# A change to a kernel

A Trainium2 kernel in raw Bass. Each change is traced through the code before it is run; then its result is given, and at the end why.

## The inputs

From the reference program:

~~~python
kernel_name = 'mk_gnn_ffn_d2_gnn_r8_f85f87'
~~~

The reference program's inputs, by name, type and shape:

~~~text
x: float32 [6250, 256]
src: int32 [200000]
dst: int32 [200000]
L0_gnn_W: float32 [256, 8, 32]
L0_gnn_att_src: float32 [8, 32]
L0_gnn_att_dst: float32 [8, 32]
L0_gnn_bias: float32 [256]
L0_ffn_gamma: float32 [256]
L0_ffn_beta: float32 [256]
L0_ffn_Wr: float32 [256, 8]
L0_ffn_br: float32 [8]
L0_ffn_W1: float32 [8, 256, 512]
L0_ffn_b1: float32 [8, 512]
L0_ffn_W2: float32 [8, 512, 256]
L0_ffn_b2: float32 [8, 256]
L1_gnn_W_f: float32 [128, 256]
L1_gnn_W_b: float32 [128, 256]
L1_gnn_bias_param: float32 [256]
L1_ffn_gate_w: float32 [256, 8]
L1_ffn_gate_b: float32 [8]
L1_ffn_w1: float32 [8, 256, 1024]
L1_ffn_b1: float32 [8, 1024]
L1_ffn_w2: float32 [8, 1024, 256]
L1_ffn_b2: float32 [8, 256]
~~~

## The kernel

This version passes the check below. Parts that the changes do not touch are left out, as marked.

~~~python
from contextlib import ExitStack
import concourse.bass as bass
from concourse import mybir
F32 = mybir.dt.float32
BF16 = mybir.dt.bfloat16
I32 = mybir.dt.int32
ALU = mybir.AluOpType
ACT = mybir.ActivationFunctionType
AX = mybir.AxisListType
P = 128
EPS = 1e-5
NEG_BIG = -1.0e38
# ... lines 13 to 15 left out
STEPS = 8
TILES = STEPS * SUB
# ... lines 18 to 26 left out
class Shapes:
    def __init__(self, x, src, gat_W, w1, w2):
        self.N, self.D = x.shape
        self.E = src.shape[0]
        self.H = gat_W.shape[1]
# ... lines 32 to 46 left out
        self.BATCH = -(-(self.BLOCKS + self.NT) // STEPS)
        self.SG = -(-(self.BATCH * STEPS + STEPS) // P)
# ... lines 49 to 55 left out
class Core:
    def __init__(self, nc, ctx):
        self.nc, self.ctx = nc, ctx
        self.used = []
    def sem(self, name):
        self.used.append(self.nc.alloc_semaphore(name))
        return self.used[-1]
# ... lines 63 to 66 left out
    def sems(self, name, n):
        return [self.sem(f"{name}_{j}") for j in range(n)]
    def sb(self, ctx, name, shape, dt=F32):
        return ctx.enter_context(self.nc.sbuf_tensor(name, shape, dt))
    def ps(self, ctx, name, shape, dt=F32):
# ... lines 72 to 75 left out
    def __init__(self, eng, sem, start=0):
        self.eng, self.sem, self.n = eng, sem, start
# ... lines 78 to 85 left out
class RoundTable:
# ... lines 87 to 89 left out
    def fetch(self, i):
# ... lines 91 to 93 left out
        _, values = self.nc.values_load_multi_w_load_instructions(
            self.row[:, bass.ds(start + skip, n)], engines=(self.engine,), min_val=0, max_val=self.top,
# ... lines 96 to 98 left out
def staged(eng, steps, stages, depth, tables=()):
    def tick(i, j):
        for s, stage in stages:
            back, slot = (0, j - s) if j >= s else (1, j - s + depth)
            if not isinstance(i, int):
                stage(i - back, slot, i * depth + (j - s), False)
            elif 0 <= i * depth + j - s < steps:
                stage(i - back, slot, i * depth + j - s, i == back)
# ... lines 107 to 109 left out
    rounds = steps // depth
# ... lines 111 to 114 left out
    with eng.Fori(2, rounds) as i:
# ... lines 116 to 118 left out
    if any(lag for lag, _ in stages):
        fetch(rounds)
    for j in range(max(lag for lag, _ in stages)):
        tick(rounds, j)
# ... lines 123 to 126 left out
def setup(k, S, ins, C):
# ... lines 128 to 131 left out
    tr = k.sem("wfb_transposed")
    with ExitStack() as ctx:
# ... lines 134 to 141 left out
        def row(v):
            return v.rearrange("(a d) -> a d", a=1).partition_broadcast(P) if len(v.shape) == 1 else v
        loads = [
            *[(C.waug[:, t, 0:S.W - 1].rearrange("p (h c) -> p h c", c=S.HW)[:, :, 0:S.HD],
               ins["L0_gnn_W"][t * P:(t + 1) * P, :, :]) for t in range(2)],
            (att[:, 0, :], ins["L0_gnn_att_src"].rearrange("h d -> (h d)").partition_broadcast(P)),
            (att[:, 1, :], ins["L0_gnn_att_dst"].rearrange("h d -> (h d)").partition_broadcast(P)),
            (C.gat_bias[:, :], ins["L0_gnn_bias"].partition_broadcast(P)),
            (C.gamma[:, :], ins["L0_ffn_gamma"].partition_broadcast(P)),
            (C.beta[:, :], ins["L0_ffn_beta"].partition_broadcast(P)),
            (C.wr[:, :, :], ins["L0_ffn_Wr"].rearrange("(c p) n -> p c n", p=P)),
            (C.br[:, :], ins["L0_ffn_br"].partition_broadcast(P)),
            (wraw[:, 0, :], ins["L1_gnn_W_f"]),
            (wraw[:, 1, :], ins["L1_gnn_W_b"]),
            (C.gnn_bias[:, :], ins["L1_gnn_bias_param"].partition_broadcast(P)),
            (C.wg[:, :, :], ins["L1_ffn_gate_w"].rearrange("(c p) n -> p c n", p=P)),
            (C.bg[:, :], ins["L1_ffn_gate_b"].partition_broadcast(P)),
# ... lines 159 to 169 left out
        def _(dve):
# ... lines 171 to 176 left out
            c.mark(dve.tensor_copy(C.wiota[:, :], wi[:, :]))
            c.mark(dve.memset(C.ones[:, :], 1.0))
            c.mark(dve.memset(C.eps[:, :], EPS))
            c.mark(dve.memset(C.one[:, :], 1.0))
# ... lines 181 to 189 left out
            dve.wait_ge(tr, 1)
            c.link(dve.tensor_copy(C.wfb[:, :, :], pt[:, :, :].rearrange("p (c a) n -> p c (a n)", c=2)))
        @block.tensor
        def _(pe):
# ... lines 194 to 198 left out
            last.then_inc(tr, 1)
def project_nodes(k, S, C, tag, x_res, rhs, n_out, out_sb, xn_all=None, load_x=None, affine=None, zeroed=(), xn_rows=None):
# ... lines 201 to 214 left out
    with ExitStack() as ctx:
# ... lines 216 to 226 left out
        def tile_of(t, g, j):
            return t[:, bass.ds(g * GROUP + j, 1), :].rearrange("p a d -> p (a d)")
# ... lines 229 to 253 left out
        def _(dve):
            if load_x is not None:
                dve.wait_ge(xl, 1 + 16 * (S.NT // GROUP + 1))
            def group(g, first):
# ... lines 258 to 261 left out
                for j in range(GROUP):
                    dve.wait_ge(ln, at + (j + 1))
                    dve.nop(nofuse=True)
# ... lines 265 to 302 left out
        def _(act):
            def root(g):
# ... lines 305 to 307 left out
                else:
                    act.wait_ge(ln, g * ops + 2 * GROUP)
                    nc.scalar.activation(sd[:, :], mv[:, :, 1], ACT.Sqrt, bias=C.eps[:, 0:1]).then_inc(rt, 1)
# ... lines 311 to 380 left out
def edge_lists(k, S, ins, T):
# ... lines 382 to 391 left out
    with ExitStack() as ctx:
# ... lines 393 to 407 left out
        def cells(first, pitch, parts, groups):
            return bass.AP(tensor=dst.tensor, offset=first, ap=[[pitch, parts], [P * BLK, groups], [1, 1]])
# ... lines 410 to 443 left out
        def _(dve):
            c = Chain(dve, ch)
            def flat(t):
# ... lines 447 to 451 left out
            c.mark(dve.tensor_scalar(flat(hi_i), flat(si), P.bit_length() - 1, None, ALU.arith_shift_right))
            c.mark(dve.tensor_scalar(flat(sf), flat(si), float(S.ROWS - 1), None, ALU.min))
            c.mark(dve.tensor_copy(df[:, :, :], di[:, :, own]))
            dve.wait_ge(ch, 3)
            c.mark(dve.tensor_copy(hi[:, :], flat(hi_i)))
            c.mark(dve.scalar_tensor_tensor(out=lo[:, :], in0=flat(hi_i), scalar=-float(P), in1=flat(si),
                                            op0=ALU.mult, op1=ALU.add))
            c.mark(dve.scalar_tensor_tensor(out=flat(low), in0=flat(hi_i), scalar=-float(P), in1=flat(si),
# ... lines 460 to 462 left out
            dve.tensor_scalar(flat(fs), flat(fs), NEG_BIG, None, ALU.mult)
            c.mark(dve.tensor_scalar(flat(fe), flat(fe), NEG_BIG, None, ALU.mult))
class SourceCount:
    def __init__(self, k, S, C, T, ctx, out):
        self.S, self.C, self.T, self.out = S, C, T, out
# ... lines 468 to 484 left out
    def onehots(self, dve, t):
        if t >= 2:
            dve.wait_ge(self.cu, t - 1)
        at = slice(t * CH, (t + 1) * CH)
        for out, data, w in ((self.ohl, self.lo, P), (self.ohh, self.hi, self.S.NT)):
            shape = [P, CH // 2, w, 2]
            last = dve.tensor_tensor(out[:, t % 2, :, :, :],
                                     data[:, at].rearrange("p (u t) -> p u t", t=2).unsqueeze(2).to_broadcast(shape),
                                     self.io[:, 0:w, :].unsqueeze(1).to_broadcast(shape), ALU.is_equal)
        last.then_inc(self.co, 1)
# ... lines 495 to 503 left out
def edge_tables(k, S, C, ins, T):
    nc = k.nc
    NB, NJ, NQ, SG = S.BLOCKS, S.BATCHES, S.SUPER, S.SG
    GS = P // STEPS
# ... lines 508 to 518 left out
    sg = k.sems("step_rows_gathered", SG)
# ... lines 520 to 525 left out
    rg = k.sems("block_rows_gathered", NJ)
# ... lines 527 to 530 left out
    with ExitStack() as ctx:
        d0 = k.sb(ctx, "block_first", [1, NB], I32)
        d1 = k.sb(ctx, "block_last", [1, NB], I32)
        e0 = k.sb(ctx, "block_first_unit", [1, NB], I32)
        e1 = k.sb(ctx, "block_last_unit", [1, NB], I32)
        gf = k.sb(ctx, "group_first", [1, NB])
        gl_f = k.sb(ctx, "group_last", [1, NB])
        row = k.sb(ctx, "unit_rows", [1, 2, 2, NB])
        un = k.sb(ctx, "unit_counts", [1, NB])
        zero = k.sb(ctx, "unit_zero", [1, NB])
        wide = k.sb(ctx, "unit_rows_wide", [P, 2, 2, NB])
        cmp = k.sb(ctx, "unit_compare", [P, NB])
        junk = k.sb(ctx, "unit_junk", [P, NB])
# ... lines 544 to 548 left out
        sb = k.sb(ctx, "step_block", [P, SG])
# ... lines 550 to 578 left out
        half = -(-NB // 2)
        cuts = [(a, min(a + half, NB)) for a in (0, half)]
# ... lines 581 to 585 left out
        def _(sp):
            ends = dst[0:(NB - 1) * BLK].rearrange("(a b e) -> a b e", a=1, e=BLK)
            last = dst[(NB - 1) * BLK:S.E].rearrange("(a e) -> a e", a=1)
            sp.dma_start(d0[:, 0:NB - 1], ends[:, :, 0], allow_slow_non_contiguous=True).then_inc(ld, 16)
            sp.dma_start(d1[:, 0:NB - 1], ends[:, :, BLK - 1], allow_slow_non_contiguous=True).then_inc(ld, 16)
            sp.dma_start(d0[:, NB - 1:NB], last[:, 0:1]).then_inc(ld, 16)
            sp.dma_start(d1[:, NB - 1:NB], last[:, S.E - (NB - 1) * BLK - 1:]).then_inc(ld, 16)
# ... lines 593 to 597 left out
            for j in range(SG):
                sp.wait_ge(sd, j + 1)
                at = slice(j * P, (j + 1) * P)
                sp.dma_start(T.local[at, :], sl[:, j, :]).then_inc(sv, 16)
# ... lines 602 to 607 left out
                for m in range(GS):
                    for rows, own in ((T.idx, sx), (T.minus, sn)):
                        sp.dma_start(rows[j * GS + m, :, :],
                                     own[:, j, m * STEPS:(m + 1) * STEPS, :].rearrange("p k t -> p (k t)")).then_inc(xs, 16)
# ... lines 612 to 624 left out
        def _(pool):
# ... lines 626 to 629 left out
            for j in range(SG):
                pool.indirect_dma_start(
                    out=sr[:, j, :, :, :].rearrange("p a t e -> p (a t e)"), out_offset=None, in_=T.gat[:, :],
                    in_offset=bass.IndirectOffsetOnAxis(ap=sb_i[:, j:j + 1], axis=0)).then_inc(sg[j], 16)
            pool.wait_ge(bi, 1)
            for j in range(NJ):
                pool.indirect_dma_start(
                    out=vr[:, j, :, :].rearrange("p a e -> p (a e)"), out_offset=None, in_=T.gnn[:, :],
                    in_offset=bass.IndirectOffsetOnAxis(ap=bk_i[:, j:j + 1], axis=0)).then_inc(rg[j], 16)
        @block.vector
        def _(dve):
# ... lines 641 to 646 left out
            c.link(dve.tensor_scalar(rep[:, 1, :], C.wiota[0:UNITS, 0:1].to_broadcast([UNITS, P]), 0.0, None,
# ... lines 648 to 653 left out
            for m, shift in enumerate((P.bit_length() - 1, QUAD.bit_length() - 1)):
# ... lines 655 to 658 left out
                c.link(dve.tensor_tensor(row[:, m, 1, 0:NB - 1], gf[:, 1:NB], gl_f[:, 0:NB - 1], ALU.is_equal))
                c.mark(dve.tensor_scalar(un[:, 0:1], gl_f[:, 0:1], 1.0, None, ALU.add))
                c.link(dve.tensor_tensor(un[:, 1:NB], gl_f[:, 1:NB], gl_f[:, 0:NB - 1], ALU.subtract))
                c.link(dve.tensor_tensor(un[:, 1:NB], un[:, 1:NB], row[:, m, 1, 0:NB - 1], ALU.add))
                c.link(dve.tensor_tensor_scan(row[:, m, 0, :], zero[:, :], un[:, :], 0.0, ALU.add, ALU.add))
                dve.nop(nofuse=True).then_inc(rr, 1)
# ... lines 665 to 669 left out
            def place(m, groups, block_of, shared):
                for j in range(groups):
                    c.link(dve.tensor_scalar(cmp[:, :], wide[:, m, 0, :], kn[:, j:j + 1], 0.0, ALU.is_le, ALU.add,
                                             accum_out=block_of[:, j:j + 1]))
                    c.link(dve.tensor_tensor_reduce(out=junk[:, :], in0=cmp[:, :], in1=wide[:, m, 1, :], scale=1.0,
# ... lines 675 to 683 left out
            dve.nop(nofuse=True).then_inc(bs, 1)
# ... lines 685 to 690 left out
            dve.nop(nofuse=True).then_inc(bi, 1)
            count.table(dve)
            for j in range(SG):
# ... lines 694 to 700 left out
                for t in counted(j):
                    count.onehots(dve, t)
            for j in range(NJ):
                dve.wait_ge(rg[j], 16)
                dve.tensor_scalar(vr[:, j, 0, :], vr[:, j, 0, :], gc[:, j:j + 1], None, ALU.subtract).then_inc(cr, 1)
                for t in counted(SG + j):
                    count.onehots(dve, t)
# ... lines 708 to 765 left out
def gat_edges(k, S, C, T, acc):
    nc = k.nc
    H, HD, HW, W, NT = S.H, S.HD, S.HW, S.W, S.NT
    NB = S.BATCH
    RING = 4
    FEATS = W - 1
    TH = TILES * H
    PIECES = 3
    BANKS = 4
    PART = TILES // 4
    CHAIN = 9
    io = k.sem("gat_iota")
    cn = k.sem("gat_constants_ready")
    wt = k.sem("gat_windows_loaded")
# ... lines 780 to 789 stand in the diff
    vr = k.sem("gat_dst_terms_read")
    us = k.sem("gat_src_terms_packed")
    xt = k.sem("gat_src_terms_turned")
    ct = k.sem("gat_tile_totals_ready")
    cm = k.sem("gat_tile_totals_moved")
    cs = k.sem("gat_tile_carries_ready")
    ce = k.sem("gat_tile_carries_moved")
    mx = k.sem("gat_maxima_ready")
# ... lines 798 to 800 left out
    ms = k.sem("gat_messages_ready")
    rp = k.sem("gat_rescale_ready")
    rs = k.sem("gat_window_rescaled")
    sc = k.sem("gat_step_summed")
    ad = k.sem("gat_step_added")
    ch = k.sem("gat_exponent_chain")
    with ExitStack() as ctx:
        tab = k.sb(ctx, "gat_windows", [1, S.SG * P], I32)
# ... lines 809 to 817 stand in the diff
        tsel = k.sb(ctx, "gat_tile_select", [TH, TILES])
# ... lines 819 to 825 stand in the diff
        pp = k.sb(ctx, "gat_previous", [H, 1])
        car = k.sb(ctx, "gat_carries", [TH, 2])
        junk = k.sb(ctx, "gat_junk", [TH, 2, TILES])
        u = k.sb(ctx, "gat_src_terms", [P, TH])
        v = k.sb(ctx, "gat_dst_terms", [P, TILES, H])
        z = k.sb(ctx, "gat_sums", [P, 2 * TH + H])
        q = k.sb(ctx, "gat_exponents", [P, TH + H])
        f = k.sb(ctx, "gat_factors", [1, 2, H])
        pXM = k.ps(ctx, "gat_turned_ps", [P, 2, P])
        pX, pM = pXM[:, 0, :], pXM[:, 1, :]
        pW = k.ps(ctx, "gat_numerators_ps", [P, TILES, H])
        pV = k.ps(ctx, "gat_dst_terms_ps", [P, TILES, PIECES, H])
# ... lines 838 to 841 left out
        def until(eng, sem, value):
            if not isinstance(value, int) or value > 0:
                eng.wait_ge(sem, value)
        def rounds(eng, slot, tail):
            for n in range(RING):
                slot(n, 0, n)
            with eng.Fori(1, NB // RING) as i:
                for a in range(RING):
                    slot(i * RING + a, i, RING + a)
            for n in range(NB, NB + tail):
                slot(n, n // RING, n)
        def windows(engine, first, n):
            _, values = nc.values_load_multi_w_load_instructions(
                tab[0:1, bass.ds(first, n)], engines=(engine,), min_val=0, max_val=NT - 1,
                skip_runtime_bounds_check_because="the windows were clamped to their range when they were built")
            return values
# ... lines 858 to 865 stand in the diff
                sp.dma_start(idx[:, b, :], T.idx[bass.ds(n, 1), :, :].rearrange("a p t -> p (a t)")).then_inc(li[b], 16)
                if a >= RING:
                    sp.wait_ge(oc, n - (RING - 1))
                    sp.nop(nofuse=True)
                sp.dma_start(tgt[:, b, :], T.minus[bass.ds(n, 1), :, :].rearrange("a p t -> p (a t)")).then_inc(lk[b], 16)
                if a >= RING:
                    sp.wait_ge(mx, n - (RING - 1))
                    sp.nop(nofuse=True)
                rows = T.flags[bass.ds(n * TILES, TILES), :]
# ... lines 875 to 886 stand in the diff
            def slot(n, i, a):
                b = a % RING
                pool.wait_ge(li[b], i * 16 + 16)
                pool.nop(nofuse=True)
                if a >= RING:
                    pool.wait_ge(sc, n * STEPS - STEPS * (RING - 1))
                    pool.nop(nofuse=True)
                for t in range(TILES):
                    pool.indirect_dma_start(
                        out=g[:, b, t, :], out_offset=None, in_=T.h[:, :],
                        in_offset=bass.IndirectOffsetOnAxis(ap=idx[:, b, t:t + 1], axis=0)).then_inc(ga[b], 16)
# ... lines 898 to 904 stand in the diff
                nc.scalar.copy(u[:, :].rearrange("p (t h) -> p t h", h=H),
                               g[:, b, :, 0:FEATS].rearrange("p t (h c) -> p t h c", c=HW)[:, :, :, HD]).then_inc(us, 1)
            def numerators(k, a):
                b = a % RING
                act.wait_ge(eq, k + 1)
                nc.scalar.activation(pW[:, :, :].rearrange("p t h -> p (t h)"), q[:, 0:TH], ACT.Exp)
# ... lines 911 to 923 stand in the diff
                if a >= RING:
                    act.wait_ge(sc, n * STEPS - STEPS * (RING - 1))
                for t in range(TILES):
# ... lines 927 to 943 stand in the diff
            dve.wait_ge(io, 1)
            dve.tensor_copy(run[:, 0, 0:TILES], sel_i[:, :]).then_inc(cn, 1)
            dve.memset(cb[:, :, :, :], NEG_BIG).then_inc(cn, 1)
# ... lines 947 to 965 stand in the diff
                dve.wait_ge(xt, k + 1)
                dve.tensor_tensor_scan(run[:, 0, :], fl[:, b, 0, :], pX, NEG_BIG, ALU.add, ALU.max).then_inc(ch, 1)
                dve.tensor_tensor_scan(run[:, 1, ::-1], fl[:, b, 1, ::-1], pXM[:, 0, ::-1], NEG_BIG, ALU.add, ALU.max).then_inc(ch, 1)
                dve.wait_ge(ch, k * CHAIN + 2)
                dve.tensor_scalar(rhs[:, 0, :], tsel[:, :], run[:, 0, P - 1:P], None, ALU.mult)
                dve.tensor_scalar(rhs[:, 1, :], tsel[:, :], run[:, 1, 0:1], None, ALU.mult).then_inc(ct, 1)
            def carries(k, a):
                b, m = a % RING, a % 2
# ... lines 974 to 984 left out
            def maxima(k, a):
                b = a % RING
                dve.wait_ge(ce, k + 1)
                for n in range(2):
                    dve.tensor_tensor_reduce(out=junk[:, n, :], in0=pH[:, A_CAR + n * TILES:A_CAR + (n + 1) * TILES],
                                             in1=tsel[:, :], scale=1.0, scalar=0.0, op0=ALU.mult, op1=ALU.add,
                                             accum_out=car[:, n:n + 1]).then_inc(ch, 1)
                dve.wait_ge(ch, k * CHAIN + 4)
                dve.tensor_tensor_scan(run[:, 0, :], fl[:, b, 0, :], pX, car[:, 0:1], ALU.add, ALU.max).then_inc(ch, 1)
                dve.wait_ge(ch, k * CHAIN + 5)
                dve.tensor_tensor_scan(run[:, 1, ::-1], fl[:, b, 1, ::-1], run[:, 0, ::-1], car[:, 1:2],
                                       ALU.add, ALU.max).then_inc(mx, 1)
            def exponents(k, a):
                dve.wait_ge(pv, k + 1)
                dve.tensor_reduce(v[:, :, :], pV[:, :, :, :].rearrange("p t s h -> p t h s"), AX.X, ALU.add).then_inc(vr, 1)
# ... lines 1000 to 1008 left out
                until(dve, ex, k)
# ... lines 1010 to 1019 left out
            def window(w):
                return acc[:, bass.ds(w, 1), :].rearrange("p a c -> p (a c)")
            def rescale(j, w):
                dve.wait_ge(rp, j + 1)
                until(dve, ad, j * STEPS)
# ... lines 1025 to 1027 left out
            def add(j, s, w):
                dve.wait_ge(sc, j * STEPS + (s + 1))
                if s:
                    dve.wait_ge(ad, j * STEPS + s)
# ... lines 1032 to 1034 left out
            def slot(n, i, a):
                chain, now, tail = 1 <= a <= NB, 2 <= a <= NB + 1, 3 <= a <= NB + 2
                h = STEPS // 2
                if now and tail:
                    w = windows(mybir.EngineType.DVE, (n - 3) * STEPS + h, STEPS)
                elif now:
                    w = [None] * h + list(windows(mybir.EngineType.DVE, (n - 2) * STEPS, h))
                elif tail:
                    w = windows(mybir.EngineType.DVE, (n - 3) * STEPS + h, h)
# ... lines 1044 to 1063 left out
                        add(n - 2, s, w[h + s])
                if now:
                    messages(n - 2, a - 2, 3)
                if chain:
                    exponents(n - 1, a - 1)
                if now:
                    for s in (2, 3):
                        add(n - 2, s, w[h + s])
# ... lines 1072 to 1080 stand in the diff
                pe.wait_ge(oc, j + 1)
                until(pe, rs, j)
                out = pH[:, A_RES:A_RES + FEATS].rearrange("p (h c) -> p h c", c=HW)
                first = o[0:1, a % RING, 0, :]
                pe.matmul(out, first, f[:, a % 2, :].unsqueeze(2).to_broadcast([1, H, HW]), start=True, stop=False)
                pe.matmul(out, first, minus[:, :].rearrange("p (h c) -> p h c", c=HW), start=False, stop=True).then_inc(rp, 1)
            def turn_terms(k):
                pe.wait_ge(us, k + 1)
                until(pe, mx, k)
                until(pe, eq, k)
# ... lines 1091 to 1095 left out
            def move_carries(k, a):
                pe.wait_ge(cs, k + 1)
                until(pe, eq, k)
                for n in range(2):
                    pe.matmul(pH[:, A_CAR + n * TILES:A_CAR + (n + 1) * TILES], eselT[:, :],
                              cb[:, a % 2, n, n:n + TILES], start=True, stop=True)
                pe.transpose(pH[0:1, A_PREV:A_PREV + H], pp[:, :], C.ident[0:H, 0:H]).then_inc(ce, 1)
            def turn_maxima(k):
                pe.wait_ge(mx, k + 1)
                pe.transpose(pM, run[:, 1, :], C.ident[:, :]).then_inc(mt, 1)
            def scatter(j, a, s):
                b = a % RING
                if s % 2 == 0:
                    pe.wait_ge(ms, j * 4 + (s // 2 + 1))
                if s == 0:
                    pe.wait_ge(oc, j + 1)
                until(pe, ad, j * STEPS + (s + 1 - BANKS))
                for t in range(SUB):
# ... lines 1114 to 1124 stand in the diff
            def slot(n, i, a):
                chain, now, tail = 1 <= a <= NB, 2 <= a <= NB + 1, 3 <= a <= NB + 2
                h = STEPS // 2
                if a < NB:
                    w = windows(mybir.EngineType.PE, n * STEPS, STEPS)
                if now:
                    factors(n - 2, a - 2)
                if chain:
# ... lines 1133 to 1137 left out
                    move_totals(n - 1)
                if now:
                    for s in (0, 1):
                        scatter(n - 2, a - 2, s)
                if chain:
                    move_carries(n - 1, a - 1)
                    turn_maxima(n - 1)
                if now:
# ... lines 1146 to 1152 stand in the diff
            rounds(pe, slot, 3)
def gat_finish(k, S, C, acc, x_res, x_dram):
    nc = k.nc
    NT, H, HD, HW, D = S.NT, S.H, S.HD, S.HW, S.D
    NG = NT // GROUP
    FEATS = S.W - 1
    xm = k.sem("residual_pad_clear")
    xl = k.sems("residual_x_loaded", 2)
# ... lines 1161 to 1167 left out
        last = NG - 1
# ... lines 1169 to 1203 left out
def zero_fill(eng, bufs, zf, sem):
    n = 0
    for buf in bufs:
        flat = buf.rearrange("(p r) d -> p (r d)", p=P)
        for at in range(0, flat.shape[1], ZCOLS):
            w = min(ZCOLS, flat.shape[1] - at)
            eng.dma_start(flat[:, at:at + w], zf[:, 0:w]).then_inc(sem, 16)
            n += 16
    return n
def gnn_split(k, S, C, T, z, x_res, zb3):
# ... lines 1214 to 1221 left out
    zs = k.sems("zf_pieces_stored", 2)
# ... lines 1223 to 1290 left out
def gnn_dense(k, S, C, T, z, x_res, zb3, acc):
    nc = k.nc
    NT, NQ, NC = S.NT, S.SUPER, PAIRS
# ... lines 1294 to 1304 left out
    cl = k.sems("codes_loaded", SLOTS)
# ... lines 1306 to 1315 left out
    zg = k.sems("front_rows_gathered", 2)
    with ExitStack() as ctx:
# ... lines 1318 to 1332 left out
        py = k.ps(ctx, "back_ps", [P, 512])
# ... lines 1334 to 1336 left out
        def until(eng, sem, value):
            if not isinstance(value, int) or value > 0:
                eng.wait_ge(sem, value)
        def supersteps(eng, slot, tail):
            for q in range(BODY):
                slot(q, 0, q)
            with eng.Fori(1, NQ // BODY) as i:
                for a in range(BODY):
                    slot(i * BODY + a, i, BODY + a)
            for q in range(NQ // BODY * BODY, NQ + tail):
                slot(q, q // BODY, q)
# ... lines 1348 to 1351 left out
        def _(sp):
# ... lines 1353 to 1357 left out
            def turn(q):
                sp.wait_ge(ae, NC * (q + 1))
                if q:
                    sp.wait_ge(te, 16 * q)
                if q >= SLOTS:
                    sp.wait_ge(yf, CHUNKS * ((q - SLOTS) // 2 + 1))
                sp.dma_start_transpose(AV[:, q % SLOTS, :].rearrange("p (h n) -> p h n", h=NT),
                                       AT[:, q % 2, :, :].rearrange("p h v -> p (h v)")).then_inc(te, 16)
            for q in range(SLOTS - 1):
                load(q)
            for q in range(NQ):
                if q + SLOTS - 1 < NQ:
                    load(q + SLOTS - 1)
                turn(q)
        @block.gpsimd
        def _(pool):
            pool.iota(i2_i[:, :], pattern=[[1, 2 * P]], base=0, channel_multiplier=0).then_inc(io, 1)
            pool.iota(pat_i[:, :, :], pattern=[[1, NT], [NT, QUAD]], base=0, channel_multiplier=0).then_inc(io, 1)
            for s in range(NQ):
# ... lines 1377 to 1379 left out
                pool.indirect_dma_start(
                    out=zfv[:, s % SLOTS, :], out_offset=None, in_=T.zf3[:, :],
                    in_offset=bass.IndirectOffsetOnAxis(ap=C.vnode[:, s:s + 1], axis=0)).then_inc(zg[r % 2], 16)
        @block.vector
        def _(dve):
# ... lines 1385 to 1392 left out
            def onehots(q, r, k, c):
                n = c // DUO % SLOTS
                if c == 0:
                    dve.wait_ge(cl[k % SLOTS], r * 16 + 16)
                until(dve, bu, q * NC + (c + DUO - DUO * SLOTS))
                at = slice(2 * HITS * c, 2 * HITS * (c + DUO))
                for out, table, w, a in ((ol, io_b, P, 1), (oj, pat, CW, 0)):
                    shape = [P, QUADS, w, HITS]
                    last = dve.tensor_tensor(out[:, n, :, :, :],
                                             ct[:, k % SLOTS, a, at].rearrange("p (u t) -> p u t", t=HITS).unsqueeze(2)
                                             .to_broadcast(shape),
                                             table[:, :, :].unsqueeze(1).to_broadcast(shape), ALU.is_equal)
                last.then_inc(oh, 1)
            def add_front(q, k, c):
# ... lines 1407 to 1410 left out
                until(dve, ya, f - (CHUNKS - 1) if k >= 5 else 0)
                dve.tensor_tensor(yfT[:, at:at + CN], yfT[:, at:at + CN], pf[:, n, 0:CN], ALU.add).then_inc(ya, 1)
            def sum_back(q, k):
                n = (k - 1) % 2
                dve.wait_ge(yb, q)
                until(dve, mg, q - 2)
                dve.tensor_scalar(mrg[:, n, :], i2[:, :], C.vlocal[:, bass.ds(q - 1, 1)], None, ALU.is_equal)
                dve.tensor_reduce(ybv[:, n, :], py[:, 0:3 * P].rearrange("p (s f) -> p f s", s=3), AX.X,
                                  ALU.add).then_inc(yr, 1)
            def add_back(q, k):
                w = dve.value_load(C.swin[0:1, bass.ds(q - 2, 1)], min_val=0, max_val=NT - 1)
                dve.wait_ge(mg, q - 1)
                until(dve, md, q - 2)
                rows = acc[:, bass.ds(w, 2), :].rearrange("p a f -> p (a f)")
# ... lines 1425 to 1432 left out
            def slot(q, r, k):
                for c in range(NC):
                    if k < NQ and c % DUO == 0:
                        onehots(q, r, k, c)
# ... lines 1437 to 1440 left out
            supersteps(dve, slot, 4)
        @block.scalar
        def _(act):
            act.wait_ge(io, 7)
            def slot(q, r, k):
# ... lines 1446 to 1453 left out
            supersteps(act, slot, 0)
        @block.tensor
        def _(pe):
            pe.wait_ge(io, 7)
            def build(q, k, c):
# ... lines 1459 to 1461 left out
                until(pe, ae, q * NC + (c - 1))
# ... lines 1463 to 1467 left out
            def back(q, k, g):
                if g == 0:
                    pe.wait_ge(ae, q * NC)
                    until(pe, yr, q - 1)
# ... lines 1472 to 1477 left out
            def merge(q, k):
                pe.wait_ge(yr, q - 1)
                until(pe, md, q - 2)
# ... lines 1481 to 1484 left out
            def front(q, r, k, c):
# ... lines 1486 to 1490 left out
                until(pe, ya, q * HALF + ((c - 1) // 2 - 3 * HALF - 1))
# ... lines 1492 to 1497 left out
            def slot(q, r, k):
# ... lines 1499 to 1507 left out
            supersteps(pe, slot, 3)
def gnn_finish(k, S, C, T, z, acc, x_res):
# ... lines 1510 to 1513 left out
    xl = k.sems("residual_loaded", NT // GROUP)
# ... lines 1515 to 1561 left out
def route(k, S, C, tag, tok, logits, bias, choices, n_exp, capacity, src_of, dst_of, weight, gtab):
    nc = k.nc
    NT, X = S.NT, n_exp
# ... lines 1565 to 1574 left out
    RING = 4
    with ExitStack() as ctx:
        lg = k.sb(ctx, f"{tag}_logits", [P, NT, X])
        t0 = k.sb(ctx, f"{tag}_t0", [P, NT, X])
        pv = k.sb(ctx, f"{tag}_pv", [P, NT, X])
# ... lines 1580 to 1602 left out
        ot = k.sb(ctx, f"{tag}_onehot_tile", [P, RING, tiles])
# ... lines 1604 to 1616 left out
        def _(dve):
            c = Chain(dve, ch)
            tt, ts = dve.tensor_tensor, dve.tensor_scalar
            c.link(tt(lg[:, :, :], logits[:, :, :], over(bias[:, :]), ALU.add))
            c.link(dve.memset(zero[:, :], 0.0))
            c.link(ts(valid[:, :], C.wiota[:, :], float(S.N) - 0.5, None, ALU.is_lt))
# ... lines 1623 to 1629 left out
            if choices == 2:
                first_of(lg, mx[:, 0, :], mk[:, 0, :, :])
                c.link(dve.tensor_copy(pv[:, :, :], lg[:, :, :]))
                c.link(ts(t0[:, :, :], mk[:, 0, :, :], 2.0 * NEG_BIG, None, ALU.mult))
                c.link(tt(pv[:, :, :], pv[:, :, :], t0[:, :, :], ALU.add))
                c.link(dve.tensor_reduce(mx[:, 1, :], pv[:, :, :], AX.X, ALU.max))
                first_of(pv, mx[:, 1, :], mk[:, 1, :, :])
                c.link(tt(dd[:, :], mx[:, 1, :], mx[:, 0, :], ALU.subtract))
                dve.nop(nofuse=True).then_inc(ex, 1)
# ... lines 1639 to 1643 left out
            else:
                c.link(tt(pv[:, :, :], lg[:, :, :], wide(mx[:, 0, :]), ALU.subtract))
                dve.nop(nofuse=True).then_inc(ex, 1)
# ... lines 1647 to 1649 left out
                c.link(tt(pv[:, :, :], pos[:, :, :], wide(dd[:, :]), ALU.mult))
                c.link(dve.tensor_reduce(mx[:, 0, :], pv[:, :, :], AX.X, ALU.max))
                first_of(pv, mx[:, 0, :], mk[:, 0, :, :])
# ... lines 1653 to 1655 left out
            dve.nop(nofuse=True).then_inc(mr, 1)
# ... lines 1657 to 1677 left out
            for n in range(choices):
# ... lines 1679 to 1698 left out
                c.link(ts(own[:, n, :], C.wiota[:, :], float(n * S.ROWS + 1), None, ALU.add))
            for m in range(choices * NT):
# ... lines 1701 to 1704 left out
                ts(ot[:, m % RING, :], C.iota[:, 0:tiles], hi[:, n, i:i + 1], own[:, n, i:i + 1],
# ... lines 1706 to 1709 left out
            c.link(ts(spare[:, :], C.iota[:, 0:tiles], float(P), C.wiota[:, 0:1], ALU.mult, ALU.add))
# ... lines 1711 to 1718 left out
        def _(act):
# ... lines 1720 to 1722 left out
            else:
                nc.scalar.activation(pos[:, :, :], pv[:, :, :], ACT.Exp).then_inc(eo, 1)
        @block.tensor
        def _(pe):
            pe.wait_ge(mr, 1)
            flat = both[:, :, :].rearrange("p n x -> p (n x)")
            pe.matmul(pk[:, 0:NT * X], C.upper[:, :], flat, start=True, stop=True)
            pe.matmul(pt[:, 0:NT * X], C.ones[:, :], flat, start=True, stop=True).then_inc(rk, 1)
            for m in range(choices * NT):
                pe.wait_ge(oh, m + 1)
                pe.matmul(pi[:, :], ol[:, m % RING, :], ot[:, m % RING, :], start=m == 0,
                          stop=m == choices * NT - 1).then_inc(ou, 1)
def experts(k, S, C, tag, tok, groups, F, func, xn, y, src_of, dst_of, w1, b1, w2, b2, expert_of):
# ... lines 1736 to 1739 left out
    wl = k.sems(f"{tag}_weights_loaded", 2)
    xl = k.sems(f"{tag}_rows_loaded", 2)
# ... lines 1742 to 1747 left out
    ys = k.sems(f"{tag}_out_stored", 2)
    with ExitStack() as ctx:
# ... lines 1750 to 1759 left out
        py = k.ps(ctx, f"{tag}_out_ps", [P, 2, 512])
        block = ctx.enter_context(nc.Block())
        @block.sync
        def _(sp):
            def load(i, b, t, first):
                e = expert_of(sp, t)
                if not first:
                    sp.wait_ge(yc, (t - 1) * Q)
                    sp.nop(nofuse=True)
                sp.dma_start(w1s[:, b, :, :], w1[bass.ds(e, 1), :, :].rearrange("a (c p) f -> p (a c) f", p=P)).then_inc(wl[b], 16)
                sp.dma_start(b1s[:, b, :], b1[bass.ds(e, 1), :].rearrange("a (p c) -> p (a c)", p=P)).then_inc(wl[b], 16)
                sp.dma_start(w2s[:, b, :, :], w2[bass.ds(e, 1), :, :].rearrange("a (p c) d -> p (a c) d", p=P)).then_inc(wl[b], 16)
                sp.dma_start(b2s[:, b, :], b2[bass.ds(e, 1), :].rearrange("a d -> (a d)").partition_broadcast(P)).then_inc(wl[b], 16)
            staged(sp, groups, [(0, load)], 2)
        @block.gpsimd
        def _(pool):
            def take(t):
                if t >= 2:
                    pool.wait_ge(tp, 2 * (t - 1))
                for q in range(Q):
                    pool.indirect_dma_start(
                        out=xr[:, t % 2, q, :], out_offset=None, in_=xn[:, :],
                        in_offset=bass.IndirectOffsetOnAxis(ap=src_of[:, t * Q + q:t * Q + q + 1], axis=0)).then_inc(xl[t % 2], 16)
            def put(t):
                pool.wait_ge(yc, (t + 1) * Q)
                for q in range(Q):
                    pool.indirect_dma_start(
                        out=y[:, :], out_offset=bass.IndirectOffsetOnAxis(ap=dst_of[:, t * Q + q:t * Q + q + 1], axis=0),
# ... lines 1788 to 1796 left out
        def _(pe):
            def turn(i, b, t, first):
                pe.wait_ge(xl[b], i * (16 * Q) + 16 * Q)
                if not (first and b == 0):
                    pe.wait_ge(tc, t * 2)
                for c in range(2):
                    for q in range(Q):
                        last = pe.transpose(px[:, c, q * P:(q + 1) * P], xr[:, b, q, c * P:(c + 1) * P], C.ident[:, :])
                    last.then_inc(tp, 1)
# ... lines 1806 to 1824 left out
            staged(pe, groups, [(1, hidden), (0, turn), (1, outs)], 2)
        @block.scalar
        def _(act):
            def hidden(i, b, t, first):
                for f in range(FC):
# ... lines 1830 to 1832 left out
                    nc.scalar.activation(hT[:, f, :], ph[:, f % 2, 0:tok], func, bias=b1s[:, b, f:f + 1]).then_inc(hc, 1)
# ... lines 1834 to 1849 left out
def combine(k, S, tag, choices, weight, rows, x_res, guard, out):
# ... lines 1851 to 1853 left out
    gt = k.sems(f"{tag}_rows_taken", parts)
# ... lines 1855 to 1858 left out
    with ExitStack() as ctx:
# ... lines 1860 to 1894 left out
        def _(act):
            for g in range(parts):
                act.wait_ge(gt[g], 16 * choices)
                for n in range(choices):
                    for i in range(g * GROUP, (g + 1) * GROUP):
                        last = nc.scalar.activation(y[:, n, i, :], y[:, n, i, :], ACT.Copy, scale=weight[:, n, i:i + 1])
# ... lines 1901 to 1925 left out
def gnn_moe_kernel(nc, ins, out):
    S = Shapes(ins["x"], ins["src"], ins["L0_gnn_W"], ins["L0_ffn_W1"], ins["L1_ffn_w1"])
    NT, D, H = S.NT, S.D, S.H
    with ExitStack() as top:
        k = Core(nc, top)
        C, T = Namespace(), Namespace()
        C.ident = k.sb(top, "ident", [P, P])
        C.ones = k.sb(top, "ones", [P, P])
        C.iota = k.sb(top, "iota", [P, P])
        C.upper = k.sb(top, "upper", [P, P])
        C.lower = k.sb(top, "lower", [P, P])
        C.wiota = k.sb(top, "wiota", [P, NT])
        C.eps = k.sb(top, "eps", [P, 1])
        C.one = k.sb(top, "one", [P, 1])
        C.waug = k.sb(top, "w_aug", [P, 2, D + 2 * H])
        C.wfb = k.sb(top, "w_fb", [P, 2, D])
        C.wr = k.sb(top, "w_router", [P, 2, S.NX1])
        C.wg = k.sb(top, "w_gate", [P, 2, S.NX2])
        C.br = k.sb(top, "b_router", [P, S.NX1])
        C.bg = k.sb(top, "b_gate", [P, S.NX2])
        C.gat_bias = k.sb(top, "gat_bias", [P, D])
        C.gnn_bias = k.sb(top, "gnn_bias", [P, D])
        C.gamma = k.sb(top, "gamma", [P, D])
        C.beta = k.sb(top, "beta", [P, D])
        C.in_deg = k.sb(top, "in_deg", [P, NT])
        C.out_deg = k.sb(top, "out_deg", [P, NT])
        C.dinv = k.sb(top, "inv_root_degrees", [P, 2, NT])
        C.vnode = k.sb(top, "vrow_nodes", [P, S.SUPER], I32)
        C.vlocal = k.sb(top, "vrow_local", [P, S.SUPER])
        C.swin = k.sb(top, "super_window", [1, S.SUPER], I32)
        T.h = k.dram("h_rows", [NT * P, S.W])
        T.x = k.dram("residual_rows", [NT * P, D])
        T.zf3 = k.dram("zf_piece_rows", [NT * P, 3 * P], BF16)
        T.gnn = k.dram("gnn_block_rows", [S.BG * P, 2 * BLK])
        T.gat = k.dram("gat_block_rows", [S.BG * P, 4 * BLK])
        T.idx = k.dram("gat_batch_sources", [S.SG * P // STEPS, P, TILES], I32)
        T.minus = k.dram("gat_batch_minus_targets", [S.SG * P // STEPS, P, TILES])
        T.local = k.dram("gat_step_targets", [S.SG * P, BLK], BF16)
        T.flags = k.dram("gat_tile_flags", [S.SG * P * SUB, 2 * P])
        T.least = k.dram("gat_tile_least", [2, S.SG * P * SUB])
        T.window = k.dram("gat_step_windows", [S.SG * P], I32)
        T.hi = k.dram("source_his", [P, S.BG * BLK], BF16)
        T.lo = k.dram("source_los", [P, S.BG * BLK], BF16)
        T.group = k.dram("unit_groups", [S.BATCHES * P])
        T.codes = k.dram("unit_codes", [S.BATCHES * P // UNITS, P, 4 * UNITS], BF16)
        T.xn = k.dram("normal_rows", [S.ROWS, D])
        T.y1 = k.dram("moe1_rows_out", [2 * S.ROWS + S.G1 * TOK1, D])
        T.y2 = k.dram("moe2_rows_out", [S.ROWS + S.G2 * TOK2, D])
# ... lines 1974 to 1990 left out
        def moe(tag, tok, rhs, bias, choices, X, capacity, affine, groups, F, func, y, w, guard, store):
            with ExitStack() as ctx:
# ... lines 1993 to 1996 left out
                with ExitStack() as inner:
# ... lines 1998 to 2000 left out
                    route(k, S, C, tag, tok, logits, bias, choices, X, capacity, src_of, dst_of, weight, gtab)
                per = groups // X
                if capacity is None:
                    def expert_of(eng, t):
                        return eng.value_load(gtab[0:1, bass.ds(t, 1)], min_val=0, max_val=X - 1)
# ... lines 2006 to 2022 left out
        moe("moe2", TOK2, C.wg, C.bg, 1, S.NX2, S.CAP, None, S.G2, S.F2, ACT.Relu, T.y2,
# ... lines 2024 to 2043 left out
~~~

## The check

Each version is built for the chip and then run in the instruction-level simulator with its race detector on. The run must end, and the outputs must be finite and agree with the reference within bounds. A version can fail by a data race, a semaphore race, a deadlock, NaN or inf, wrong values, a read of memory that it has not written, or a refusal by the build. The simulator fills memory that was never written with NaN and refuses most reads of bytes that still belong to an earlier tile. The race detector takes semaphore waits and drains, with what follows from them, as order. Queue order serves between TensorE's matmuls and transposes, except in the row-tile case below; on another engine it does not order a compute instruction's write after an earlier compute instruction's read, whatever the distance. It also counts as data races, when nothing orders them, two engines on one PSUM bank and 32-partition quadrant, reads included; two matmuls from different row tiles of one tiling mode into one bank and quadrant; and two Pool instructions in which different Q7 cores both read or both write the same 16 partitions, the cores being counted from each operand's start partition. A wait on an engine's compute instruction covers its earlier compute instructions. Most reads of SBUF or PSUM bytes last written under another tensor's name are refused, padding included.

## Change 1, to the kernel above

~~~diff
--- before.py
+++ after.py
@@ -780,10 +780,9 @@
     li = k.sems("gat_sources_loaded", RING)
     lk = k.sems("gat_minus_targets_loaded", RING)
     lg = k.sems("gat_flags_loaded", RING)
-    lt = k.sems("gat_targets_loaded", 2)
     ga = k.sems("gat_rows_gathered", RING)
-    ot = k.sem("gat_onehot_T_ready")
-    ab = k.sem("gat_distances_ready")
+    ot = k.sem("gat_onehot_bf_ready")
+    tr = k.sem("gat_onehot_turned")
     od = k.sem("gat_onehot_distances_ready")
     oc = k.sem("gat_onehot_ready")
     pv = k.sem("gat_dst_terms_ready")
@@ -809,9 +808,9 @@
         idx = k.sb(ctx, "gat_sources", [P, RING, TILES], I32)
         fl = k.sb(ctx, "gat_flags", [TH, RING, 2, P])
         lst = k.sb(ctx, "gat_least", [H, RING, 2, TILES])
-        loc = k.sb(ctx, "gat_targets", [P, 2, TILES * P], BF16)
+        ob = k.sb(ctx, "gat_onehot_bf", [P, TILES, P], BF16)
         g = k.sb(ctx, "gat_rows", [P, RING, TILES, W])
-        oT = k.sb(ctx, "gat_onehot_T", [P, TILES, P], BF16)
+        oT = k.sb(ctx, "gat_onehot_T", [P, 2, TILES, P], BF16)
         o = k.sb(ctx, "gat_onehot", [P, RING, TILES, P])
         tgt = k.sb(ctx, "gat_minus_targets", [P, RING, TILES])
         sel_i = k.sb(ctx, "gat_select_int", [P, TILES], I32)
@@ -819,7 +818,6 @@
         esel = k.sb(ctx, "gat_head_select", [TH, H])
         eselT = k.sb(ctx, "gat_head_select_T", [H, TH])
         minus = k.sb(ctx, "gat_minus_one", [1, FEATS])
-        nodes = k.sb(ctx, "gat_minus_node", [P, 1])
         run = k.sb(ctx, "gat_running", [TH, 2, P])
         rhs = k.sb(ctx, "gat_tile_totals", [TH, 2, TILES])
         cb = k.sb(ctx, "gat_tile_carries", [H, 2, 2, TILES + 1])
@@ -858,8 +856,17 @@
         @block.sync
         def _(sp):
             sp.dma_start(tab[:, :], T.window.rearrange("(b k) -> b k", b=1)).then_inc(wt, 16)
+            def turn(n, a):
+                sp.wait_ge(ot, n + 1)
+                sp.nop(nofuse=True)
+                until(sp, pv, n - 1)
+                sp.nop(nofuse=True)
+                sp.dma_start_transpose(oT[:, a % 2, :, :], ob[:, :, :].rearrange("p t n -> p (t n)")).then_inc(tr, 16)
             def slot(n, i, a):
                 b = a % RING
+                if a >= NB:
+                    turn(n - 1, a - 1)
+                    return
                 if a >= RING:
                     sp.wait_ge(ga[b], i * (16 * TILES))
                     sp.nop(nofuse=True)
@@ -875,12 +882,10 @@
                 sp.dma_start(fl[:, b, :, :].rearrange("p a e -> p (a e)"), rows.unsqueeze(1).to_broadcast([TILES, H, 2 * P]))\
                   .then_inc(lg[b], 16)
                 sp.dma_start(lst[:, b, :, :], T.least[:, bass.ds(n * TILES, TILES)].partition_broadcast(H)).then_inc(lg[b], 16)
-                if a >= 2:
-                    sp.wait_ge(ot, n - 1)
+                if a >= 1:
+                    turn(n - 1, a - 1)
                     sp.nop(nofuse=True)
-                sp.dma_start(loc[:, b % 2, :], T.local[bass.ds(n * STEPS, STEPS), :].rearrange("k e -> (k e)").partition_broadcast(P))\
-                  .then_inc(lt[b % 2], 16)
-            rounds(sp, slot, 0)
+            rounds(sp, slot, 1)
         @block.gpsimd
         def _(pool):
             pool.iota(sel_i[:, :], pattern=[[H, TILES]], base=0, channel_multiplier=-1).then_inc(io, 1)
@@ -898,7 +903,7 @@
             rounds(pool, slot, 0)
         @block.scalar
         def _(act):
-            act.wait_ge(cn, 7)
+            act.wait_ge(cn, 6)
             def src_terms(k, i, a):
                 b = a % RING
                 act.wait_ge(ga[b], i * (16 * TILES) + 16 * TILES)
@@ -911,13 +916,6 @@
                 nc.scalar.activation(g[:, b, :, 0:FEATS].rearrange("p t (h c) -> p t h c", c=HW)[:, :, :, HD],
                                      q[:, 0:TH].rearrange("p (t h) -> p t h", h=H), ACT.Exp)
                 nc.scalar.activation(f[:, a % 2, :], q[0:1, TH:TH + H], ACT.Exp).then_inc(ex, 1)
-            def turned_onehots(n, i, a):
-                act.wait_ge(lt[a % 2], (i * 2 + a % RING // 2) * 16 + 16)
-                until(act, pv, n)
-                flat = oT[:, :, :].rearrange("p t e -> p (t e)")
-                nc.scalar.activation(loc[:, a % 2, :], loc[:, a % 2, :], ACT.Abs, bias=nodes[:, 0:1]).then_inc(ab, 1)
-                act.wait_ge(ab, n + 1)
-                nc.scalar.activation(flat, loc[:, a % 2, :], ACT.Relu, bias=C.one[:, 0:1], scale=-1.0).then_inc(ot, 1)
             def onehots(n, i, a):
                 b = a % RING
                 act.wait_ge(lk[b], i * 16 + 16)
@@ -927,17 +925,18 @@
                     last = nc.scalar.activation(o[:, b, t, :], C.iota[:, :], ACT.Abs, bias=tgt[:, b, t:t + 1])
                 last.then_inc(od, 1)
                 act.wait_ge(od, n + 1)
+                until(act, tr, n * 16)
                 flat = o[:, b, :, :].rearrange("p t e -> p (t e)")
+                nc.scalar.activation(ob[:, :, :].rearrange("p t n -> p (t n)"), flat, ACT.Relu, bias=C.one[:, 0:1],
+                                     scale=-1.0).then_inc(ot, 1)
                 nc.scalar.activation(flat, flat, ACT.Relu, bias=C.one[:, 0:1], scale=-1.0).then_inc(oc, 1)
             def slot(n, i, a):
                 if 1 <= a <= NB:
                     src_terms(n - 1, i - (1 if a % RING == 0 else 0), a - 1)
                 if a < NB:
-                    turned_onehots(n, i, a)
+                    onehots(n, i, a)
                 if 1 <= a <= NB:
                     numerators(n - 1, a - 1)
-                if a < NB:
-                    onehots(n, i, a)
             rounds(act, slot, 1)
         @block.vector
         def _(dve):
@@ -947,19 +946,18 @@
             dve.memset(z[:, :], 0.0).then_inc(cn, 1)
             dve.memset(q[:, :], 0.0).then_inc(cn, 1)
             dve.memset(minus[:, :], -1.0).then_inc(cn, 1)
-            dve.tensor_scalar(nodes[:, :], C.wiota[:, 0:1], -1.0, None, ALU.mult).then_inc(cn, 1)
             dve.memset(acc[:, :, :], 0.0).then_inc(cn, 1)
-            dve.wait_ge(cn, 7)
+            dve.wait_ge(cn, 6)
             dve.tensor_scalar(tsel[:, :], run[:, 0, 0:TILES], 0.0, None, ALU.is_le).then_inc(cn, 1)
             dve.tensor_scalar(run[:, 1, 0:TILES], run[:, 0, 0:TILES], -float(H), None, ALU.is_gt).then_inc(cn, 1)
+            dve.wait_ge(cn, 8)
+            dve.tensor_tensor(tsel[:, :], tsel[:, :], run[:, 1, 0:TILES], ALU.mult).then_inc(cn, 1)
             dve.wait_ge(cn, 9)
-            dve.tensor_tensor(tsel[:, :], tsel[:, :], run[:, 1, 0:TILES], ALU.mult).then_inc(cn, 1)
-            dve.wait_ge(cn, 10)
             dve.tensor_reduce(esel[:, :], C.ident[:, :].rearrange("p (t h) -> p h t", h=H), AX.X, ALU.add).then_inc(cn, 1)
             dve.wait_ge(wt, 16)
+            dve.wait_ge(cn, 11)
+            dve.tensor_copy(eselT[:, :], pXM[0:H, 0, :]).then_inc(cn, 1)
             dve.wait_ge(cn, 12)
-            dve.tensor_copy(eselT[:, :], pXM[0:H, 0, :]).then_inc(cn, 1)
-            dve.wait_ge(cn, 13)
             def totals(k, i, a):
                 b = a % RING
                 dve.wait_ge(lg[b], i * 32 + 32)
@@ -1072,9 +1070,9 @@
             rounds(dve, slot, 3)
         @block.tensor
         def _(pe):
-            pe.wait_ge(cn, 11)
+            pe.wait_ge(cn, 10)
             pe.transpose(pXM[0:H, 0, :], esel[:, :], C.ident[:, :]).then_inc(cn, 1)
-            pe.wait_ge(cn, 13)
+            pe.wait_ge(cn, 12)
             pe.wait_ge(wt, 16)
             def factors(j, a):
                 pe.wait_ge(ex, j + 1)
@@ -1114,11 +1112,11 @@
                     last = pe.matmul(po[:, s % BANKS, 0:W], o[:, b, s * SUB + t, :], g[:, b, s * SUB + t, :],
                                      start=t == 0, stop=t == SUB - 1)
                 last.then_inc(sc, 1)
-            def dst_terms(n, w):
-                pe.wait_ge(ot, n + 1)
+            def dst_terms(n, a, w):
+                pe.wait_ge(tr, n * 16 + 16)
                 until(pe, vr, n)
                 for t in range(TILES):
-                    last = pe.matmul(pV[:, t, :, :].rearrange("p s h -> p (s h)"), oT[:, t, :],
+                    last = pe.matmul(pV[:, t, :, :].rearrange("p s h -> p (s h)"), oT[:, a % 2, t, :],
                                      C.adst[:, bass.ds(w[t // SUB], 1), :].rearrange("p a h -> p (a h)"),
                                      start=True, stop=True)
                 last.then_inc(pv, 1)
@@ -1146,7 +1144,7 @@
                     for s in (2, 3):
                         scatter(n - 2, a - 2, s)
                 if a < NB:
-                    dst_terms(n, w)
+                    dst_terms(n, a, w)
                 if now:
                     for s in (h, h + 1):
                         scatter(n - 2, a - 2, s)
~~~

### Trace

1. The diff in order.
 - Semaphores: `lt` (2) and `ab` go, `tr` is added, and `ot` is renamed to count the bf16 one-hots.
 - Buffers: `loc` [P, 2, TILES*P] goes, `ob` [P, TILES, P] comes in, `oT` grows to two slots, and `nodes` goes.
 - SP: a new `turn` issues `dma_start_transpose` from `ob` to `oT[:, a % 2]` with +16 on `tr`. The target load is removed, and the tail of `rounds` becomes 1.
 - ACT: the `cn` wait becomes 6 and `turned_onehots` is removed. `onehots` gains a Relu from `o` into `ob` and moves ahead of `numerators`.
 - DVE: the `nodes` write is removed and the `cn` waits drop by one.
 - PE: the `cn` waits drop by one. `dst_terms` takes `a`, waits on `tr` and reads `oT[:, a % 2, t, :]`.

2. Space. Before, `loc` took 2*TILES*256 bytes and `oT` TILES*256, three units in all. After, `ob` takes one unit and `oT` two, again three. `nodes` is gone. Nothing grows.

3. Do the `cn` counts still meet? The increments are the copy to `run`, then memsets of `cb`, `z`, `q`, `minus` and `acc`, so 6. DVE waits 6, the two `tensor_scalar`s give 8, and it waits 8. The product gives 9, it waits 9, and `esel` gives 10. PE waits 10 and its transpose gives 11. DVE waits 11, its `eselT` copy gives 12, and both wait 12. ACT waits 6, which still covers the memsets of `q` and `z`. This closes.

4. Is the DMA transpose legal? The dtype is bf16, the destination is SBUF, the queue is SP (HWDGE) and there are 128 partitions. The DMA page of the Trainium skill asks for these, with 32-byte alignment; the slot step of TILES*256 bytes keeps that alignment relative to the tensor's start. The operand form (3-D output, 2-D input) is that of `AV`/`AT` in `gnn_dense`. The page also warns of two transposing streams in flight. Only SP transposes in this block, and step 5 shows one transfer at a time.

5. Can waits on `tr` be met by the wrong increments? Transfer n is issued after `sp.wait_ge(ot, n + 1)`. ACT raises `ot` to n+1 only after `until(act, tr, n * 16)`, so transfers 0..n-1 have fully landed. For n = 0 there is no wait and none is needed. For n = 5 ACT waits 80, the full five transfers. PE waits n*16+16, which only transfer n can complete. At most one transfer is in flight, so this closes.

6. Is `oT` reused safely? Transfer n writes slot n % 2, last read by `dst_terms(n-2)`, whose last matmul takes `pv` to n-1. `turn` has `until(sp, pv, n - 1)`. For transfers 0 and 1 the wait is skipped and the slots are fresh. In the loop `turn(n - 1, a - 1)` has a-1 = 3..6 with n = 4i..4i+3, so the parities agree, and PE uses a = 4..7 for its own n. In the tail, SP's `slot(NB, NB // RING, NB)` takes the `a >= NB` branch and turns NB-1. The loop's a stays at 7 or below. The number of transfers is NB, as `dst_terms` needs.

7. Is `ob` reused safely? Batch n writes `ob` after `tr` >= 16n, so the read by transfer n-1 is over. The transfer's own read follows `ot` >= n+1, raised by the writing activation. This closes.

8. Does any cycle of waits form? SP slot n loads batch n's `idx`, `tgt` and flags before `turn(n-1)`, which waits `ot` >= n. ACT reaches that in slot n-1 from loads issued in SP slot n-1. ACT slot n waits `sc` >= 8(n-3), which means batches up to n-4 are summed. PE does the last steps of batch n-4 in its slot n-1, which needs `numerators(n-3)` and earlier work but not `numerators(n-1)`. For n = 4, `sc` >= 8 needs batch 0, finished in PE slot 3. `dst_terms(2)` there needs transfer 2, issued in SP slot 3, where no ring waits exist yet. At n = 8, SP waits `oc` >= 5 and `mx` >= 5, both for batch 4, well behind. No cycle appears in the printed lines; parts of the PE and DVE slots are left out.

9. Do the values agree? `o` holds |iota - target|, and the Relu of 1 - x makes it 1 at the target and 0 elsewhere, exact in bf16. Transposing each 128-column block puts nodes on columns and edges on rows exchanged, which is the stationary operand that `dst_terms` reads as `oT[:, a % 2, t, :]`. The values are right if accesses are ordered.

10. The two neighbouring activations in `onehots` remain. The lines are:
 `act.wait_ge(od, n + 1)` and `until(act, tr, n * 16)`, then
 `nc.scalar.activation(ob[...], flat, ACT.Relu, ...).then_inc(ot, 1)`, then
 `nc.scalar.activation(flat, flat, ACT.Relu, ...).then_inc(oc, 1)`.
 Here `flat` is `o[:, b, :, :]`. The first activation reads all of slot b. The second writes all of slot b on the same engine. Does anything order that write after the read?

11. Waits by ACT between the two: none. The `od` wait covers the Abs instructions, which come before the first Relu. The `tr` wait concerns transfer n-1. `ot` = n+1 would prove the first Relu finished, but ACT never waits on it here; only SP does, in `turn`. The first trip n = 0 shows it: ACT waits `od` >= 1, reads `o[:, 0]` into `ob`, then writes `o[:, 0]` with no wait between. A middle trip (n = 5, slot 1) and the last are the same.

12. Could ACT's queue order close it? The check states that on an engine other than TensorE queue order does not order a write after an earlier read, whatever the distance. The second Relu's in-place read and write are one instruction, but the first Relu's read belongs to another. The removed block shows the care it took: it put `act.wait_ge(ab, n + 1)` between its Abs and its Relu. Before the change the in-place Relu on `o` was the only reader after the Abs writes on ACT, and `od` covered it. The new reader is uncovered, so this is an unordered write after read on `o`, in every batch.

13. Do other same-engine pairs on ACT suffer from the reorder? `numerators` writes the HD column of `g` after `src_terms` read it, but waits `eq`, which follows `us` through PE and DVE. That chain remains.

14. Weighing: the counts, ring slots, transposes and wait order all hold. The one fault is the unordered pair on `o` between the `ob` Relu and the in-place Relu. It is met at n = 0 on every schedule, because no wait exists to order it. Even if the real values would come out right, the race detector is expected to report a data race on `gat_onehot`.

Verdict before the run: it fails with a data race (chance of passing: 5 in 100).

### Result

The version passed the check. It also gave the right result on a Trainium2 chip.

## Why change 1 passed

A near version deadlocked:

~~~text
DeadlockException: Deadlock detected!
simulate(): machine quiescent with 9 timeline(s) still parked — deadlock:
  The program has branches, so an instruction said to be still to come may never run.
  Core 0: ACT is stuck at I-18200 (FusedRegOps, just before kernel.py:925): gat_minus_targets_loaded_0 (Sem118) is 416 and must be >= 432. Everything found on this core that adds to it has run; SP I-4098 (DMACopy, kernel.py:877) is the last in program order.
[cut]
~~~

From that version to this one:

~~~diff
--- before.py
+++ after.py
@@ -934,8 +934,6 @@
                 if 1 <= a <= NB:
                     src_terms(n - 1, i - (1 if a % RING == 0 else 0), a - 1)
-                if a == 0:
-                    onehots(0, 0, 0)
-                if a + 1 < NB:
-                    onehots(n + 1, i + (1 if a % RING == RING - 1 else 0), a + 1)
+                if a < NB:
+                    onehots(n, i, a)
                 if 1 <= a <= NB:
                     numerators(n - 1, a - 1)
~~~

The riskiest new dependence is the ring of ACT, SP and PE: ACT must make one-hots early enough for `turn`, yet only for batches that SP loads. `if a < NB:` with `onehots(n, i, a)` does both.

The near version called `onehots(n + 1, ...)` under `if a + 1 < NB`. Inside `Fori`, `a` is only 4 to 7, so that guard never sees the last batch. SP's total of 416 is 26 loads of 16 on ring slot 0; four slots fit NB = 104. The last trip has i = 25, a = 7, n = 103 and asks for batch 104, whose wait is 26*16 + 16 = 432. That is the message exactly. Now the last loop call is `onehots(103, 25, 7)`, and the tail's a = NB fails the guard.

Reuse also holds: `until(act, tr, n * 16)` keeps `ob` until the earlier transfer lands, and `until(sp, pv, n - 1)` keeps the `oT` slot.

The two Relus on `o` have no wait between them. The check's stated write-after-read rule would call that a race, yet the run reports none; no message explains this. For the chip, the Trainium skill calls ScalarE's queue strict FIFO and says that memory access is not pipelined between instructions. The second Relu also starts at the same first element. That likely explains the correct chip result, though it is no proof.

The trace in hindsight. Steps 12 and 14 went wrong. They turned `nc.scalar.activation(flat, flat, ACT.Relu, ...)` after the Relu into `ob` into a certain race. The queue-order rule as stated does support the suspicion, and the printed code has no wait that refutes it; the result contradicts the certainty, not the reading of the lines. Step 12 also leaned on the removed `act.wait_ge(ab, n + 1)`, which ordered a read after a write, a different hazard. The two Relus read the same elements, but the second writes them in place while the first writes `ob`; the check's printed rule makes no exception for that or for ScalarE's strict FIFO, so they did not refute the suspicion.

Step 8 slipped: PE slot 3 issues `dst_terms(3)`, whose transfer is issued in SP slot 4, where ring waits exist. `dst_terms(2)` belongs to PE slot 2. Step 8 also never checked the ACT guard at the last loop trip, where a is 7 while n is the last batch; step 6 did this only for SP. Steps 5, 6 and 7 closed the real buffer risks correctly.

To carry over. When a pipelined stage is moved one batch ahead in a rolled loop, test its guard at the last trip with the real batch number, since the peeled index `a` stays small there, and count the loads its wait requires.
